# A change to a kernel

A Trainium2 kernel in raw Bass. Each change is traced through the code before it is run; then its result is given, and at the end why.

## The inputs

The reference program's inputs, by name, type and shape:

~~~text
x: float32 [1, 2048, 256]
ctx_1024: float32 [1, 1601, 256]
g_xattn: float32 [1]
g_ffn: float32 [1]
L0_xattn_Wq: float32 [256, 32]
L0_xattn_bq: float32 [32]
L0_xattn_Wk: float32 [256, 32]
L0_xattn_bk: float32 [32]
L0_xattn_Wv: float32 [256, 32]
L0_xattn_bv: float32 [32]
L0_xattn_Wo: float32 [32, 256]
L0_xattn_bo: float32 [256]
L0_ffn_router_w: float32 [256, 8]
L0_ffn_router_b: float32 [8]
L0_ffn_w1: float32 [8, 256, 1024]
L0_ffn_b1: float32 [8, 1024]
L0_ffn_w2: float32 [8, 1024, 256]
L0_ffn_b2: float32 [8, 256]
~~~

## The kernel

This version passes the check below. Parts that the changes do not touch are left out, as marked.

~~~python
from contextlib import ExitStack
import numpy as np
import concourse.bass as bass
from concourse import mybir
F32 = mybir.dt.float32
F32R = mybir.dt.float32r
BF16 = mybir.dt.bfloat16
U16 = mybir.dt.uint16
I32 = mybir.dt.int32
U32 = mybir.dt.uint32
ALU = mybir.AluOpType
ACT = mybir.ActivationFunctionType
AX = mybir.AxisListType
P = 128
S = 2048
D = 256
KEYS = 1601
NH = 8
HD = 4
E = 8
TOPK = 512
FF = 1024
EPS = 1e-5
SCALE = 1.0 / np.sqrt(np.float32(D / NH))
QT = S // P
NC = 4
CT = QT // NC
CW = CT * P
NKT = -(-KEYS // P)
FULLKT = KEYS // P
KREST = KEYS - FULLKT * P
HG = 4
NG = NH // HG
KB = [(0, 512), (512, 512), (1024, 512), (1536, KREST)]
NKB = len(KB) * NG
MAXW = 401
MAXSTEP = 400
QUARTERS = 4
UQ = 2
UW = UQ * P
PARTS = CT // UQ
PER_CHUNK = NG * PARTS
UNITS = NC * PER_CHUNK
TILES = UQ * 2 * QUARTERS
LEAD = 4
PROBS = 6
ROW_V = 28
KROW_M = 24
HALF_BITS = 15
DIGIT = 3
WAYS = 1 << DIGIT
STEPS = HALF_BITS // DIGIT
SPLIT_T = 8
BIG = 4096.0
KD = D // P
NF = FF // P
UP_BANKS = (3, 4, 7)
NT = TOPK // P
PAIRS = NF // 2
LAG = 2
STEPS_F = NF - LAG
DOWN = STEPS_F + NT
C_ID, C_LOW, C_GRP = 0, 128, 256
C_MASK = 384
C_HEAD = 389
C_PT = 391
C_ONE = C_PT + 2 * QT
C_ALL = C_ONE + 128
C_IOTA = C_ALL
C_END = C_IOTA + P
def constants():
# ... lines 72 to 89 left out
    c[:, C_IOTA:] = np.arange(P)[None, :]
    digits = np.arange(1, WAYS)[None, :] << (DIGIT * np.arange(STEPS - 1, -1, -1))[:, None]
    return c, np.ascontiguousarray(np.broadcast_to(digits.astype(np.float32)[None, :, :, None], (P, STEPS, WAYS - 1, E)))
def build(nc, x, ctxt, g_x, g_f, Wq, bq, Wk, bk, Wv, bv, Wo, bo, rw, rb, w1, b1, w2, b2, cf, cdigits, out, x2d):
    x_v = x.rearrange("o (p t) d -> (o p) t d", t=QT)
# ... lines 95 to 101 left out
    with es:
        def sb(name, shape, dt=F32):
            return es.enter_context(nc.sbuf_tensor(name, shape, dt))
        def sem(name):
            return es.enter_context(nc.semaphore(name))
        cst = sb("cst", [P, C_END])
        digits = sb("digits", [P, STEPS, WAYS - 1, E])
        ident = cst[:, C_ID:C_ID + P]
        ident_bf = sb("ident_bf", [P, P], BF16)
        low_bf = sb("low_bf", [P, P], BF16)
        ones_bf = sb("ones_bf", [P, P], BF16)
# ... lines 113 to 126 left out
        def ar(name, shape, dt=F32):
            return arena.enter_context(nc.sbuf_tensor(name, shape, dt))
        kpad = ar("kpad", [P, NG, 2, KEYS], BF16)
        vp = ar("vp", [P, NKT, NG, HG, 32])
        qrows = ar("qrows", [P, NG, S], BF16)
# ... lines 132 to 142 left out
        on = ar("on", [P, CT, NG, HG, HD])
# ... lines 144 to 167 left out
        with nc.sbuf_tensor("ctx_sb", [P, NKT, D], F32) as ctx_sb, nc.sbuf_tensor("ctxT", [P, KD, KEYS], F32) as ctxT:
            pass
        probs = ar("probs", [P, PROBS, HG, UW])
        x2 = ar("x2", [P, CT, D])
        x2T = ar("x2T", [P, KD, CW])
        onT = ar("onT", [NH * HD, CW])
        arena.close()
        toks = sb("toks", [P, NT, D])
        tokh = sb("tokh", [P, KD, TOPK], F32R)
        tokl = sb("tokl", [P, KD, TOPK], F32R)
        hf = sb("hf", [P, 2, TOPK])
        h1h = sb("h1h", [P, NF, TOPK], F32R)
        h1l = sb("h1l", [P, NF, TOPK], F32R)
        onehot = sb("onehot", [P, P, QT], BF16)
        hit = sb("hit", [P, QT, NT], BF16)
        dat_hit = sb("dat_hit", [P, QT, NT, 5], BF16)
        posi = sb("posi", [P, E * QT], I32)
        pos_tile = sb("pos_tile", [P, E * QT], I32)
        pos_row = sb("pos_row", [P, E * QT], BF16)
        biased = sb("biased", [P, NT, D])
        eo = sb("eo", [P, NT, D])
        rmax = sb("rmax", [P, QT])
        rex = sb("rex", [P, QT, E])
        rsum = sb("rsum", [P, QT])
        score = sb("score", [P, E, QT])
        byt = sb("byt", [P, QT, E])
        bits = sb("bits", [P, 2, QT, E], I32)
        high = sb("high", [P, QT, E], U16)
        rest = sb("rest", [P, 2, QT, E])
        low = sb("low", [P, QT, E], U16)
        ge = sb("ge", [P, WAYS - 1, QT, E], BF16)
        cand = sb("cand", [P, WAYS - 1, E], U16)
        met = sb("met", [P, 2, WAYS, E])
        tops = sb("tops", [P, 2, E])
        gteq = sb("gteq", [P, 2, E * QT], BF16)
        onesw = sb("onesw", [P, 2 * E * QT])
        runs = sb("runs", [P, 2, E, QT])
        offs = sb("offs", [P, 2, E])
        posr = sb("posr", [P, 2, E * QT])
        res = sb("res", [P, E, QT])
        dat = sb("dat", [P, E, QT, 5], BF16)
        gsum = sb("gsum", [P, NT])
        gall = sb("gall", [P, E, NT])
        idx_new = sb("idx_new", [P, NT], U32)
        idx_get = sb("idx_get", [P, NT], U32)
        idx_mid = sb("idx_mid", [P, NT], U32)
        idx_put = sb("idx_put", [P, NT], U32)
        ps = es.enter_context(nc.psum_tensor("ps", [P, 8, 512], F32))
        PV, JOB = 7, 2
        CTX_BANKS = (0, 1, 3, 6)
        job = ps[:, JOB, :]
        s_cst, s_wts, s_gate, s_rwts, s_b1, s_b2 = [sem(n) for n in ("consts_in", "weights_in", "gates_in", "router_in", "b1_in", "b2_in")]
        s_x = [sem(f"x_in{c}") for c in range(NC)]
        s_ctx = [sem(f"ctx_in{c}") for c in range(4)]
        s_zero, s_wrep, s_tg, s_bob, s_bf = [sem(n) for n in ("zeroed", "weights_spread", "tanh_done", "bo_scaled", "consts_cast")]
        s_biasp, s_bias = sem("bias_psum"), sem("bias_ready")
        s_ct, s_ctt, s_ctt1 = sem("ctx_transposed"), sem("ctx_taken_low_half"), sem("ctx_taken_high_half")
        s_kp = sem("k_projected")
        s_v, s_vp = sem("v_transposed"), sem("v_ready")
        s_st1, s_mv1, s_ve1, s_rs1, s_xn = [sem(n) for n in ("ln1_stats", "ln1_mean_var", "ln1_var_eps", "ln1_rstd", "ln1_out")]
        s_st2, s_mv2, s_ve2, s_rs2, s_x2 = [sem(n) for n in ("ln2_stats", "ln2_mean_var", "ln2_var_eps", "ln2_rstd", "ln2_out")]
        s_xb = sem("x_plus_bo")
        s_T, s_Tt, s_Q = sem("xn_transposed"), sem("xn_taken"), sem("q_projected")
        s_xf, s_c1, s_t1, s_c2, s_rows, s_kpad0, s_kpad1 = [sem(n) for n in (
            "qk_biased", "qk_high", "qk_rest", "qk_middle", "qk_rows", "k_padded_group0", "k_padded_group1")]
        s_nm, s_lgr = sem("max_negated"), sem("logits_taken")
        s_mm, s_mr, s_mp, s_mpl, s_qf = [sem(n) for n in ("max_scores", "max_reduced", "max_parts", "max_placed", "q_full")]
        s_sc, s_ex, s_pv, s_o = sem("scores"), sem("probs_ready"), sem("pv_done"), sem("o_taken")
        s_S, s_rec, s_on = sem("o_transposed"), sem("rowsum_inverse"), sem("o_normalised")
        s_N, s_Nt = sem("o_back"), sem("o_back_taken")
        s_wt = sem("wo_scaled")
        s_W, s_x1, s_X, s_Xt, s_R, s_lg = [sem(n) for n in ("wo_done", "x1_ready", "x2_transposed", "x2T_taken", "router_done", "logits")]
        s_out1, s_x2st = sem("x1_stored"), sem("x2_stored")
        s_b1p, s_b1t = sem("b1_transposed"), sem("b1_ready")
        s_dve = sem("vector_chain")
        s_rd, s_re, s_cmp, s_tot, s_gteq, s_rank = [sem(n) for n in (
            "router_shifted", "router_exp", "compared", "expert_counts", "above_and_equal", "ranks")]
        s_iota = sem("iota_spread")
        s_score, s_dat = sem("router_scores"), sem("score_parts")
        s_gat = [sem(f"rows_gathered{t}") for t in range(NT)]
        s_oh, s_sl, s_slt, s_idx, s_idxt = [sem(n) for n in ("onehots", "slots", "slots_taken", "indices", "indices_taken")]
        s_ip, s_im, s_ig = sem("put_indices"), sem("middle_indices"), sem("get_indices")
        s_tr, s_th, s_tl = sem("rows_transposed"), sem("rows_high"), sem("rows_low")
        s_w1in = [sem(f"w1_in_half{h}") for h in range(2)]
        s_w2in = [sem(f"w2_in_half{h}") for h in range(2)]
        s_w1h, s_w1l, s_w2h, s_w2l = [sem(n) for n in ("w1_high", "w1_low", "w2_high", "w2_low")]
        s_hit, s_dh = sem("slot_tiles_hit"), sem("slot_data")
        s_W1, s_hf, s_hh, s_hl = sem("up_done"), sem("h_ready"), sem("h_high"), sem("h_low")
        s_dn, s_bi, s_eo, s_put = sem("down_steps"), sem("b2_added"), sem("expert_out"), sem("rows_added")
        block = es.enter_context(nc.Block())
        def kt_rows(kt):
            return P if kt < FULLKT else KREST
        def at_least(eng, s, n):
            if isinstance(n, int) and n <= 0:
                return
            eng.wait_ge(s, n)
        def apart(eng, s, n):
            at_least(eng, s, n)
            if not isinstance(n, int):
                eng.nop(nofuse=True)
        def unit(u):
            c, r = divmod(u, PER_CHUNK)
            return c, r // PARTS, r % PARTS, r
        def tiles_by(u, i):
            if u == 0:
                return TILES + (tiles_by(1, -1) - TILES) * (i + 1) // (2 * NKT)
            return min(TILES * UNITS, TILES * (u + 1) + TILES * (i + 1 + 2 * LEAD) // (2 * NKT))
        def act_bank(n):
            return n % 3
        def dve_bank(n):
            return 3 + 2 * (n % 2)
        def band(p):
            return slice(64 * p, 64 * p + 64)
        PLACE = 10
        O_THIS, O_LAST, BACK_AT, WO_AT = (2, 4), (0, 4), (0, 7), ((0, 10), (0, 12))
        XN_AT, Q_AT = ((0, 9), (0, 11)), ((1, 3), (1, 6))
        X2_AT, ROUTER_AT = ((2, 6), (2, 8)), ((2, 10), (2, 12))
        LAST = NC - 1
        HALF_O, HALF_BACK, HALF_WO, HALF_B1, HALF_X2, HALF_ROUTER = [(UNITS - 1, k) for k in (2, 3, 5, 8, 10, 12)]
        def part_of(c, half):
            return c if c < LAST else LAST + half
        def o_part(c, g, half):
            return NG * c + g + (half if (c, g) == (LAST, 1) else 0)
        def part_tiles(c, half):
            return range(CT) if c < LAST else range(UQ * half, UQ * half + UQ)
        LN1_AT, LN2_AT = ((0, 0), (0, 1), (0, 2), (0, 3)), ((1, 2), (1, 3), (1, 4), (1, 5))
        FIRST_VALUES, FIRST_KEYS, FIRST_QUERIES = (2, 6, 10, 13), (3, 7), 11
        BLOCKS = [("k", j, 0) for j in range(4)] + [("q", 0, 0)] + [("k", j, 1) for j in range(4)] + [("q", 0, 1)]
        def rows_of(c, g):
            return BLOCKS.index(("q", 0, g)) + 1 if c == 0 else NKB + NG * c + g + 1
        def split_rest(eng, op, n, half, w):
            apart(eng, s_rows, n)
            apart(eng, s_c1, n + 1)
            apart(eng, s_xf, n + 1)
            op.tensor_tensor(t1[:, 0:w], xf[:, half, 0:w], c1[:, 0:w], ALU.add).then_inc(s_t1, 1)
        def split_rows(eng, op, n, w, dst):
            apart(eng, s_c2, n + 1)
            op.tensor_tensor(dst, t1[:, 0:w], c2[:, 0:w], ALU.add).then_inc(s_rows, 1)
# ... lines 306 to 329 left out
            def load_w1(e, half):
                a = FF // 2 * half
                sp.dma_start(w1raw[:, :, a:a + FF // 2], w1_v[:, e, :, a:a + FF // 2]).then_inc(s_w1in[half], 16)
            def load_w2(e, half):
                a = NF // 2 * half
                sp.dma_start(w2raw[:, a:a + NF // 2, :], w2_v[:, e, a:a + NF // 2, :]).then_inc(s_w2in[half], 16)
# ... lines 336 to 364 left out
        def _(pool):
# ... lines 366 to 373 left out
            def rstd(c, mv, rs, s_mv, s_ve, s_rs):
                pool.wait_ge(s_mv, c + 1)
                nc.gpsimd.tensor_scalar(rs, mv, EPS, None, ALU.add).then_inc(s_ve, 1)
                pool.wait_ge(s_ve, c + 1)
                nc.gpsimd.tensor_tensor(rs, rs, mhalfp[:, 0:rs.shape[1]], ALU.pow).then_inc(s_rs, 1)
            def rstd_1(c):
                rstd(c, mv1[:, CT * c:CT * c + CT, 1], rstd1[:, CT * c:CT * c + CT], s_mv1, s_ve1, s_rs1)
            def rstd_2(c, half=0):
                ts = part_tiles(c, half)
                rstd(part_of(c, half), mv2[:, ts[0]:ts[-1] + 1, 1], rstd2[:, ts[0]:ts[-1] + 1], s_mv2, s_ve2, s_rs2)
            def add_rb(c):
                pool.wait_ge(s_rwts, 64)
                pool.wait_ge(s_lgr, 2 * (c + 1))
                rows = lg[:, CT * c:CT * c + CT, :]
                nc.gpsimd.tensor_tensor(rows, rows, rbb[:, :].unsqueeze(1).to_broadcast([P, CT, E]), ALU.add).then_inc(s_lg, 1)
            def add_bo(c):
                apart(pool, s_xn, c + 1)
                nc.gpsimd.tensor_tensor(xs[:, bass.ts(c, CT), :], xs[:, bass.ts(c, CT), :],
                                        bob[:, :].unsqueeze(1).to_broadcast([P, CT, D]), ALU.add).then_inc(s_xb, 1)
            def add_wo(c):
                pool.wait_ge(s_xb, c + 1)
                pool.wait_ge(s_wt, 2 * (c + 1))
                rows = xs[:, CT * c:CT * c + CT, :]
                nc.gpsimd.tensor_tensor(rows, rows, x2[:, :, :], ALU.add).then_inc(s_x1, 1)
# ... lines 398 to 409 left out
            def ln1_apply(c):
                at_least(pool, s_T, KD * c)
                pool.wait_ge(s_rs1, c + 1)
                for t in range(CT):
                    n = CT * c + t
                    last = nc.gpsimd.tensor_scalar(xn[:, t, :], xs[:, n, :], mv1[:, n, 0:1], rstd1[:, n:n + 1],
                                                   ALU.subtract, ALU.mult)
                last.then_inc(s_xn, 1)
            def ln2_apply(c):
                at_least(pool, s_X, KD * c)
                pool.wait_ge(s_x2st, 16 * (c + 1))
                pool.wait_ge(s_rs2, c + 1)
                for t in range(CT):
                    last = nc.gpsimd.tensor_scalar(x2[:, t, :], xs[:, CT * c + t, :], mv2[:, t, 0:1], rstd2[:, t:t + 1],
                                                   ALU.subtract, ALU.mult)
                last.then_inc(s_x2, 1)
# ... lines 426 to 460 left out
            def gather(e):
                pool.wait_ge(s_idx, e + 1)
                if e > 0:
                    pool.wait_ge(s_tr, KD * e)
                    nc.gpsimd.tensor_copy(idx_get[:, :], idx_new[:, :]).then_inc(s_ig, 1)
                    pool.wait_ge(s_ig, e)
                for t in range(NT):
                    nc.gpsimd.indirect_dma_start(
                        out=toks[:, t, :], out_offset=None, in_=x2d,
                        in_offset=bass.IndirectOffsetOnAxis(ap=idx_get[:, t:t + 1], axis=0)).then_inc(s_gat[t], 16)
            def keep_put(e):
                at_least(pool, s_put, 16 * NT * e)
                apart(pool, s_im, e + 1)
                nc.gpsimd.tensor_copy(idx_put[:, :], idx_mid[:, :]).then_inc(s_ip, 1)
                apart(pool, s_ip, e + 1)
            def keep_mid(e):
                for t in range(NT):
                    pool.wait_ge(s_gat[t], 16 * (e + 1))
                nc.gpsimd.tensor_copy(idx_mid[:, :], idx_get[:, :]).then_inc(s_im, 1)
                apart(pool, s_im, e + 1)
            def scatter(e):
                for t in range(NT):
                    apart(pool, s_eo, NT * e + t + 1)
                    nc.gpsimd.indirect_dma_start(
                        out=out_rows, out_offset=bass.IndirectOffsetOnAxis(ap=idx_put[:, t:t + 1], axis=0),
                        in_=eo[:, t, :], in_offset=None, compute_op=ALU.add).then_inc(s_put, 16)
# ... lines 487 to 507 left out
        def _(act):
            def take(dst, src, s):
                return nc.scalar.activation(dst, src, ACT.Copy).then_inc(s, 1)
            def qk_bias(n, half, kind, g, w, bank, s_ready, cnt_ready):
                col = NG * (kind == "k") + g
                bias = biasqk[:, col:col + 1]
                act.wait_ge(s_ready, cnt_ready)
                at_least(act, s_t1, n)
                if isinstance(n, int) and n < len(BLOCKS):
                    at_least(act, s_v, len([b for b in BLOCKS[:max(n - 1, 0)] if b[0] == "k"]))
                mask = C_MASK + 2 * (kind == "k")
                nc.scalar.activation(c1[:, 0:w], ps[:, bank, 0:w], ACT.Identity, bias=biasneg[:, col:col + 1],
                                     scale=cst[:, mask:mask + 1]).then_inc(s_c1, 1)
                nc.scalar.activation(xf[:, half, 0:w], ps[:, bank, 0:w], ACT.Identity, bias=bias).then_inc(s_xf, 1)
            def take_v(j, g, bank=PV):
                tiles, w = (4, P) if j < 3 else (1, KREST)
                if (j, g) == (0, 0):
                    act.wait_ge(s_zero, 4)
                act.wait_ge(s_v, 4 * g + j + 1)
                for t in range(tiles):
                    last = nc.scalar.activation(vp[0:w, 4 * j + t, g, :, 0:HD],
                                                ps[0:w, bank, P * t:P * t + P].rearrange("p (h r) -> p h r", h=HG)[:, :, ROW_V:], ACT.Copy)
                last.then_inc(s_vp, 1)
            def split_middle(n, kind, w):
                at_least(act, s_rows, n)
                act.wait_ge(s_t1, n + 1)
                mask = C_MASK + 2 * (kind == "k") + 1
                nc.scalar.activation(c2[:, 0:w], t1[:, 0:w], ACT.Copy, scale=cst[:, mask:mask + 1]).then_inc(s_c2, 1)
            act.wait_ge(s_cst, 16)
            nc.scalar.activation(ident_bf[:, :], ident, ACT.Copy).then_inc(s_bf, 1)
            for j in range(4):
                act.wait_ge(s_ct, KD * j + 1)
# ... lines 540 to 545 left out
                if j == 2:
                    for k in range(KD):
                        act.wait_ge(s_T, k + 1)
                        take(xnT[:, k, :], ps[:, (JOB, PV)[k], :], s_Tt)
                if j >= 2:
                    take_v(j - 2, 0)
# ... lines 552 to 557 left out
            def pad_k1(j):
                lo, w = KB[j]
                act.wait_ge(s_rows, 5 + j + 1)
                for b in range(2):
                    last = nc.scalar.activation(kpad[:, 1, b, lo:lo + w], krows[:, j % 2, 0:w], ACT.Copy,
                                                scale=cst[:, C_HEAD + b:C_HEAD + b + 1])
                last.then_inc(s_kpad1, 1)
            taken = [0]
            def next_bank():
                taken[0] += 1
                return act_bank(taken[0] - 1)
# ... lines 569 to 578 left out
            def exp(u, kt, p):
                w = kt_rows(kt)
                step = NKT * u + kt
                act.wait_ge(s_sc, 2 * step + p + 1)
                if p == 0:
                    at_least(act, s_pv, step + 1 - PROBS)
                out_p = probs[0:w, step % PROBS, 2 * p:2 * p + 2, :].rearrange("p h q -> p (h q)")
                nc.scalar.activation(out_p, ps[0:w, next_bank(), :], ACT.Exp, scale=float(SCALE)).then_inc(s_ex, 1)
            def take_o(u):
                c, g, h, r = unit(u)
                act.wait_ge(s_pv, NKT * (u + 1))
                at_least(act, s_S, NG * (c - 1) + g + 1)
                take(osb[:, g, UW * h:UW * h + UW], ps[:, PV, 0:UW], s_o)
            def q_full(u):
                c, g, h, r = unit(u)
                act.wait_ge(s_mpl, u + 1)
                at_least(act, s_sc, 2 * NKT * (u + 1 - PER_CHUNK))
                take(qfull[:, g, UW * h:UW * h + UW], ps[:, next_bank(), 0:UW], s_qf)
            def scale_wo(c, half, bank):
                act.wait_ge(s_W, 2 * c + half + 1)
                act.wait_ge(s_x2st, 16 * (c + 1))
                at_least(act, s_X, KD * c)
                nc.scalar.activation(x2[:, 2 * half:2 * half + 2, :], ps[:, bank, :].rearrange("p (t d) -> p t d", d=D), ACT.Copy,
                                     scale=tg[:, 0:1]).then_inc(s_wt, 1)
            def take_N(c, half, bank):
                act.wait_ge(s_N, part_of(c, half) + 1)
                ts = part_tiles(c, half)
                a, b = P * ts[0], P * ts[-1] + P
                take(onT[:, a:b], ps[0:NH * HD, bank, a:b], s_Nt)
            def take_X(c, k, bank):
                act.wait_ge(s_X, KD * c + k + 1)
                take(x2T[:, k, :], ps[:, bank, :], s_Xt)
            def take_X_half(half, bank):
                act.wait_ge(s_X, KD * LAST + half + 1)
                take(x2T[:, :, UW * half:UW * half + UW], ps[:, bank, :].rearrange("p (k q) -> p k q", k=KD), s_Xt)
            def take_L(c, half, bank):
                act.wait_ge(s_R, 2 * c + half + 1)
                t = CT * c + UQ * half
                take(lg[:, t:t + UQ, :], ps[:, bank, 0:UQ * E].rearrange("p (t e) -> p t e", e=E), s_lgr)
            def take_xn(c, k, bank):
                act.wait_ge(s_T, KD * c + k + 1)
                take(xnT[:, k, :], ps[:, bank, :], s_Tt)
# ... lines 621 to 651 left out
            def w1_high(e, pair):
                a = 2 * P * pair
                act.wait_ge(s_w1in[pair // 2], 16 * (e + 1))
                act.wait_ge(s_w1l, PAIRS * (e - 1) + pair + 1)
                take(w1h[:, :, a:a + 2 * P], w1raw[:, :, a:a + 2 * P], s_w1h)
# ... lines 657 to 661 left out
            def rows_high(e):
                for k in range(KD):
                    act.wait_ge(s_tr, KD * e + k + 1)
                    take(tokh[:, k, :], ps[:, 1 + k, :], s_th)
# ... lines 666 to 685 left out
        def _(dve):
            chain = [0]
            def link(ins):
                chain[0] += 1
                ins.then_inc(s_dve, 1)
                dve.wait_ge(s_dve, chain[0])
# ... lines 692 to 718 left out
            def ln1_stats(c, t):
                if t == 0:
                    dve.wait_ge(s_x[c], 16)
                last = nc.vector.bn_stats(stats1[:, CT * c + t, :], xs[:, CT * c + t, :])
                if t == CT - 1:
                    last.then_inc(s_st1, 1)
            def ln1_aggr(c):
                dve.wait_ge(s_st1, c + 1)
                for t in range(CT * c, CT * c + CT):
                    last = nc.vector.bn_aggr(mv1[:, t, :], stats1[:, t, :])
                last.then_inc(s_mv1, 1)
            def ln1_apply_first():
                dve.wait_ge(s_rs1, 1)
                for t in range(CT):
                    last = nc.vector.tensor_scalar(xn[:, t, :], xs[:, t, :], mv1[:, t, 0:1], rstd1[:, t:t + 1], ALU.subtract, ALU.mult)
                last.then_inc(s_xn, 1)
            def ln2_stats(c, t):
                half = t // UQ if c == LAST else 0
                ts = part_tiles(c, half)
                if t == ts[0]:
                    dve.wait_ge(s_x1, part_of(c, half) + 1)
                last = nc.vector.bn_stats(stats2[:, t, :], xs[:, CT * c + t, :])
                if t == ts[-1]:
                    last.then_inc(s_st2, 1)
            def ln2_aggr(c, half=0):
                dve.wait_ge(s_st2, part_of(c, half) + 1)
                for t in part_tiles(c, half):
                    last = nc.vector.bn_aggr(mv2[:, t, :], stats2[:, t, :])
                last.then_inc(s_mv2, 1)
            def ln2_apply_half(half):
                dve.wait_ge(s_x2st, 16 * (LAST + 1))
                dve.wait_ge(s_rs2, LAST + half + 1)
                for t in part_tiles(LAST, half):
                    last = nc.vector.tensor_scalar(x2[:, t, :], xs[:, CT * LAST + t, :], mv2[:, t, 0:1], rstd2[:, t:t + 1], ALU.subtract, ALU.mult)
                last.then_inc(s_x2, 1)
            def split(n, half, w, mask, dst):
                split_rest(dve, nc.vector, n, half, w)
                dve.wait_ge(s_t1, n + 1)
                nc.vector.tensor_scalar(c2[:, 0:w], t1[:, 0:w], cst[:, C_MASK + mask + 1:C_MASK + mask + 2], None, ALU.mult).then_inc(s_c2, 1)
                split_rows(dve, nc.vector, n, w, dst)
            def take_ctx(j):
                w = KB[j][1]
                dve.wait_ge(s_ct, KD * j + 2)
                nc.vector.tensor_copy(ctxT[:, 1, 512 * j:512 * j + w], ps[:, CTX_BANKS[(KD * j + 1) % 4], 0:w]).then_inc(s_ctt1, 1)
# ... lines 763 to 790 left out
            def next_bank():
                taken[0] += 1
                return dve_bank(taken[0] - 1)
            def max_tile(n):
                u, j = divmod(n, TILES)
                t, a, kq = j // (2 * QUARTERS), j // QUARTERS % 2, j % QUARTERS
                dve.wait_ge(s_mm, n + 1)
                b = next_bank()
                nc.vector.tensor_reduce(mquart[:, u % 2, t, a, :, kq], ps[:, b:b + 2, 0:MAXW], AX.X, ALU.max).then_inc(s_mr, 1)
                if j == TILES - 1:
                    max_parts(u)
            def max_parts(u):
                dve.wait_ge(s_mr, TILES * (u + 1))
                at_least(dve, s_mpl, u)
                def spread(t, row):
                    return t[:, :, :, row].rearrange("p t (b a) -> p t a b", a=2)
                nc.vector.tensor_reduce(spread(mparts, KROW_M), mquart[:, u % 2, :, :, :, :], AX.X, ALU.max, negate=True)
                nc.vector.tensor_reduce(nmax[:, :, :].rearrange("p t (b a) -> p t a b", a=2), mquart[:, u % 2, :, :, :, :], AX.X, ALU.max,
                                        negate=True).then_inc(s_nm, 1)
                dve.wait_ge(s_nm, u + 1)
                nc.vector.tensor_tensor(mparts[:, :, :, KROW_M + 1], nmax[:, :, :], mparts[:, :, :, KROW_M], ALU.subtract).then_inc(s_mp, 1)
            def normalise(c, g, half, bank):
                n, ts = o_part(c, g, half), part_tiles(c, half) if g == 1 else range(CT)
                a, b = ts[0], ts[-1] + 1
                sums = ps[:, bank, :].rearrange("p (t h r) -> p t h r", t=CT, h=HG)
                dve.wait_ge(s_S, n + 1)
                nc.vector.reciprocal(rec[:, a:b, :], sums[:, a:b, :, HD]).then_inc(s_rec, 1)
                if g == 0:
                    at_least(dve, s_N, c)
                dve.wait_ge(s_rec, n + 1)
                nc.vector.tensor_tensor(on[:, a:b, g, :, :], sums[:, a:b, :, 0:HD],
                                        rec[:, a:b, :].unsqueeze(3).to_broadcast([P, b - a, HG, HD]), ALU.mult).then_inc(s_on, 1)
            def residual_half(half, bank):
                dve.wait_ge(s_W, 2 * LAST + half + 1)
                dve.wait_ge(s_xb, LAST + 1)
                t = CT * LAST + UQ * half
                nc.vector.scalar_tensor_tensor(xs[:, t:t + UQ, :], ps[:, bank, :].rearrange("p (t d) -> p t d", d=D), tg[:, 0:1], xs[:, t:t + UQ, :],
                                               ALU.mult, ALU.add).then_inc(s_x1, 1)
            def second_norm_half(half):
                for t in part_tiles(LAST, half):
                    ln2_stats(LAST, t)
                ln2_aggr(LAST, half)
                ln2_apply_half(half)
            def w1_low(e, pair):
                a = 2 * P * pair
                dve.wait_ge(s_w1h, PAIRS * e + pair + 1)
                nc.vector.tensor_tensor(w1l[:, :, a:a + 2 * P], w1raw[:, :, a:a + 2 * P],
                                        w1h[:, :, a:a + 2 * P].bitcast(F32), ALU.subtract).then_inc(s_w1l, 1)
            def w2_split(e, pair):
                f, n = 2 * pair, PAIRS * e + pair + 1
                dve.wait_ge(s_w2in[pair // 2], 16 * (e + 1))
                dve.wait_ge(s_dn, DOWN * (e - 1) + (DOWN if pair == PAIRS - 1 else f + 2))
                nc.vector.tensor_copy(w2h[:, f:f + 2, :], w2raw[:, f:f + 2, :]).then_inc(s_w2h, 1)
                dve.wait_ge(s_w2h, n)
                nc.vector.tensor_tensor(w2l[:, f:f + 2, :], w2raw[:, f:f + 2, :],
                                        w2h[:, f:f + 2, :].bitcast(F32), ALU.subtract).then_inc(s_w2l, 1)
            def take_L_half(half, bank):
                dve.wait_ge(s_R, 2 * LAST + half + 1)
                t = CT * LAST + UQ * half
                nc.vector.tensor_tensor(lg[:, t:t + UQ, :], ps[:, bank, 0:UQ * E].rearrange("p (t e) -> p t e", e=E),
                                        rbb[:, :].unsqueeze(1).to_broadcast([P, UQ, E]), ALU.add).then_inc(s_lg, 1)
            def take_b1(bank):
                dve.wait_ge(s_b1p, 1)
                nc.vector.tensor_copy(b1T[:, :], ps[:, bank, 0:E * NF]).then_inc(s_b1t, 1)
# ... lines 855 to 912 left out
            def search_step(n, src, thr_to):
                m = met[:, n % 2, :, :]
                link(nc.vector.tensor_tensor(cand[:, :, :], digits[:, n % STEPS, :, :],
                                             m[:, 0, :].unsqueeze(1).to_broadcast([P, WAYS - 1, E]), ALU.add))
                for a, b in ((0, SPLIT_T), (SPLIT_T, QT)):
                    nc.vector.tensor_tensor(ge[:, :, a:b, :], src[:, a:b, :].unsqueeze(1).to_broadcast([P, WAYS - 1, b - a, E]),
                                            cand[:, :, :].unsqueeze(2).to_broadcast([P, WAYS - 1, b - a, E]), ALU.is_ge).then_inc(s_cmp, 1)
                beside_counts(n)
                dve.wait_ge(s_tot, n + 1)
                link(nc.vector.scalar_tensor_tensor(m[:, 1:, :], ps[:, 1, 0:(WAYS - 1) * E].rearrange("p (w e) -> p w e", e=E), float(TOPK),
                                                    cand[:, :, :], ALU.is_ge, ALU.mult))
                link(nc.vector.tensor_reduce(thr_to, m.rearrange("p w e -> p e w"), AX.X, ALU.max))
            def beside_counts(n):
# ... lines 926 to 929 left out
                if n == 2:
                    link(nc.vector.tensor_scalar(rest[:, 0, :, :], bits[:, 1, :, :], 1.0, None, ALU.add))
                if n == STEPS - 1:
                    link(nc.vector.memset(met[:, STEPS % 2, 0, :], 1.0))
                if n == STEPS:
                    nc.vector.tensor_copy(dat[:, :, :, 0:2], cst[:, C_PT:C_PT + 2 * QT].rearrange("p (t j) -> p t j", j=2)
                                          .unsqueeze(1).to_broadcast([P, E, QT, 2]))
                if n == STEPS + 1:
                    link(nc.vector.memset(onesw[:, :].rearrange("p (n t) -> p n t", t=QT)[:, :, 0], 0.0))
            for n in range(STEPS):
                search_step(n, high, met[:, (n + 1) % 2, 0, :] if n < STEPS - 1 else tops[:, 0, :])
            def by_t(a):
                return a.unsqueeze(1).to_broadcast([P, QT, E])
            link(nc.vector.tensor_tensor(rest[:, 1, :, :], high[:, :, :], by_t(tops[:, 0, :]), ALU.subtract))
            link(nc.vector.scalar_tensor_tensor(rest[:, 1, :, :].rearrange("p t e -> p (t e)"), rest[:, 1, :, :].rearrange("p t e -> p (t e)"),
                                                float(1 << 16), rest[:, 0, :, :].rearrange("p t e -> p (t e)"), ALU.mult, ALU.add))
            link(nc.vector.tensor_scalar(low[:, :, :], rest[:, 1, :, :], 0.0, 65535.0, ALU.max, ALU.min))
            for n in range(STEPS, 2 * STEPS):
                search_step(n, low, met[:, (n + 1) % 2, 0, :] if n < 2 * STEPS - 1 else tops[:, 1, :])
            for j, op in enumerate((ALU.is_gt, ALU.is_equal)):
                nc.vector.tensor_tensor(gteq[:, j, :].rearrange("p (e t) -> p t e", t=QT), low[:, :, :], by_t(tops[:, 1, :]), op).then_inc(s_gteq, 1)
# ... lines 951 to 956 left out
            link(nc.vector.tensor_tensor(runs[:, :, :, :].rearrange("p j e t -> p (j e) t"),
                                         runs[:, :, :, :].rearrange("p j e t -> p (j e) t"),
                                         offs[:, :, :].rearrange("p j e -> p (j e)").unsqueeze(2).to_broadcast([P, 2 * E, QT]), ALU.add))
            link(nc.vector.scalar_tensor_tensor(posr[:, :, :].rearrange("p j n -> p (j n)"), runs[:, :, :, :].rearrange("p j e t -> p (j e t)"),
                                                BIG + 1.0, ge_flat, ALU.subtract, ALU.mult))
# ... lines 962 to 966 left out
            def onehots(e, q):
                if q == 0:
                    at_least(dve, s_sl, e)
                a, n = NT * q, QT * e + NT * q
                nc.vector.tensor_tensor(onehot[:, :, a:a + NT], iota_x[:, :, a:a + NT],
                                        pos_row[:, n:n + NT].unsqueeze(1).to_broadcast([P, P, NT]), ALU.is_equal).then_inc(s_oh, 1)
            def hits(e):
                at_least(dve, s_sl, e)
                nc.vector.tensor_tensor(hit[:, :, :], pos_tile[:, QT * e:QT * e + QT].unsqueeze(2).to_broadcast([P, QT, NT]),
                                        iota_b[:, 0:NT].unsqueeze(1).to_broadcast([P, QT, NT]), ALU.is_equal).then_inc(s_hit, 1)
                dve.wait_ge(s_hit, e + 1)
                nc.vector.tensor_tensor(dat_hit[:, :, :, :], dat[:, e, :, :].unsqueeze(2).to_broadcast([P, QT, NT, 5]),
                                        hit[:, :, :].unsqueeze(3).to_broadcast([P, QT, NT, 5]), ALU.mult).then_inc(s_dh, 1)
            ch = chain[0]
            def slots(e):
                dve.wait_ge(s_sl, e + 1)
                got = ps[:, 0, 0:5 * NT].rearrange("p (t j) -> p t j", j=5)
                if e > 1:
                    dve.wait_ge(s_ig, e - 1)
                with nc.allow_low_precision(reason="the sum of two whole numbers below 2048 is exact"):
                    nc.vector.tensor_reduce((idx_get if e == 0 else idx_new)[:, :], got[:, :, 0:2], AX.X, ALU.add).then_inc(s_idx, 1)
                nc.vector.tensor_reduce(gsum[:, :], got[:, :, 2:5], AX.X, ALU.add).then_inc(s_slt, 1)
                dve.wait_ge(s_slt, e + 1)
                nc.vector.tensor_scalar(gall[:, e, :], gsum[:, :], tg[:, 1:2], None, ALU.mult)
            def rows_low(e):
                for k in range(KD):
                    dve.wait_ge(s_th, KD * e + k + 1)
                    nc.vector.tensor_tensor(tokl[:, k, :], ps[:, 1 + k, :], tokh[:, k, :].bitcast(F32), ALU.subtract).then_inc(s_tl, 1)
# ... lines 995 to 1026 left out
        def _(pe):
            mm = nc.tensor.matmul
            pe.wait_ge(s_wrep, 1)
            for j in range(2 * NG):
                last = mm(job[:, j:j + 1], bqkr[:, j, :], cst[0:1, C_ONE:C_ONE + 1], start=True, stop=True)
            last.then_inc(s_biasp, 1)
            def k_project(j, g, bank, ks=range(KD)):
                lo, w = KB[j]
                pe.wait_ge(s_ctt, 4 if g else j + 1)
                pe.wait_ge(s_ctt1, 4 if g else j + 1)
                for k in ks:
                    last = mm(ps[:, bank, 0:w], wkr[:, k, g, :], ctxT[:, k, lo:lo + w], start=(k == 0), stop=(k == KD - 1))
                if k == KD - 1:
                    last.then_inc(s_kp, 1)
            def transpose_v(j, g, bank=PV):
                n = BLOCKS.index(("k", j, g))
                tiles, w = (4, P) if j < 3 else (1, KREST)
                pe.wait_ge(s_xf, n + 1)
                if g == 0:
                    at_least(pe, s_vp, j)
                for t in range(tiles):
                    last = nc.tensor.transpose(ps[0:w, bank, P * t:P * t + P], xf[:, n % 2, P * t:P * t + w], ident)
                last.then_inc(s_v, 1)
            def transpose_xn(c, k, bank):
                pe.wait_ge(s_xn, c + 1)
                for t in range(CT):
                    last = nc.tensor.transpose(ps[:, bank, P * t:P * t + P], xn[:, t, P * k:P * k + P], ident)
                last.then_inc(s_T, 1)
            def q_project(c, g, bank, ks=range(KD)):
                pe.wait_ge(s_Tt, KD * (c + 1))
                for k in ks:
                    last = mm(ps[:, bank, :], wqr[:, k, g, :], xnT[:, k, :], start=(k == 0), stop=(k == KD - 1))
                if k == KD - 1:
                    last.then_inc(s_Q, 1)
            for j in range(4):
                for k in range(KD):
                    n = KD * j + k
                    pe.wait_ge(s_ctx[j], 16)
                    at_least(pe, (s_ctt, s_ctt1)[k], j - 1)
                    for t in range(4 if j < 3 else 1):
                        w = kt_rows(4 * j + t)
                        last = nc.tensor.transpose(ps[:, CTX_BANKS[n % 4], P * t:P * t + w], ctx_sb[0:w, 4 * j + t, P * k:P * k + P],
# ... lines 1069 to 1075 left out
                if j == 2:
                    transpose_xn(0, 0, JOB)
                    transpose_xn(0, 1, PV)
                    pe.wait_ge(s_Tt, KD)
                if j >= 2:
                    transpose_v(j - 2, 0)
            pe.wait_ge(s_xf, 2)
            k_project(3, 0, 5)
            q_project(0, 0, JOB)
            transpose_v(2, 0)
            transpose_v(3, 0)
            act_readers, dve_readers = [], []
            def next_act(reader):
                n = len(act_readers)
                if n >= 3:
                    pe.wait_ge(*act_readers[n - 3])
                act_readers.append(reader)
                return act_bank(n)
            def next_dve(reader):
                n = len(dve_readers)
                if n >= 2:
                    pe.wait_ge(*dve_readers[n - 2])
                dve_readers.append(reader)
                return dve_bank(n)
            def max_tile(n):
# ... lines 1101 to 1112 left out
                for b in range(2):
                    last = mm(ps[:, bank + b, 0:MAXW], qrows[band(b), g, q:q + P], kpad[band(b), g, a, lo:lo + MAXW], start=True, stop=True)
                last.then_inc(s_mm, 1)
            def place_max(u):
                c, g, h, r = unit(u)
                q = CW * c + UW * h
                pe.wait_ge(s_mp, u + 1)
                bank = next_act((s_qf, u + 1))
                mm(ps[:, bank, 0:UW], ident_bf[:, :], qrows[:, g, q:q + UW], start=True, stop=False, skip_group_check=True)
                for t in range(UQ):
                    last = mm(ps[:, bank, P * t:P * t + P], mparts[:, t, :, :].rearrange("p h r -> p (h r)"), ident_bf[:, :],
                              start=False, stop=True, skip_group_check=True)
                last.then_inc(s_mpl, 1)
            def scores(u, kt, p):
                c, g, h, r = unit(u)
                w = kt_rows(kt)
                bank = next_act((s_ex, 2 * (NKT * u + kt) + p + 1))
                for b in range(2):
                    last = mm(ps[0:w, bank, UW * b:UW * b + UW], kpad[band(p), g, b, P * kt:P * kt + w],
                              qfull[band(p), g, UW * h:UW * h + UW], start=True, stop=True)
                last.then_inc(s_sc, 1)
            def pv(u, kt):
                c, g, h, r = unit(u)
                w = kt_rows(kt)
                step = NKT * u + kt
                pe.wait_ge(s_ex, 2 * (step + 1))
                if kt == 0:
                    at_least(pe, s_o, u)
                for hh in range(HG):
                    last = mm(ps[32 * hh:32 * hh + 32, PV, 0:UW], vp[0:w, kt, g, hh, :], probs[0:w, step % PROBS, hh, :],
                              start=(kt == 0), stop=(kt == NKT - 1))
                last.then_inc(s_pv, 1)
            def transpose_o(c, g, half, bank):
                n = PER_CHUNK * c + PARTS * (g + 1)
                pe.wait_ge(s_o, n - 1 + half if (c, g) == (LAST, 1) else n)
                for t in part_tiles(c, half) if g == 1 else range(CT):
                    last = nc.tensor.transpose(ps[:, bank, P * t:P * t + P], osb[:, g, P * t:P * t + P], ident)
                last.then_inc(s_S, 1)
            def transpose_back(c, half, bank):
                pe.wait_ge(s_on, o_part(c, 1, half) + 1)
                for t in part_tiles(c, half):
                    last = nc.tensor.transpose(ps[0:NH * HD, bank, P * t:P * t + P],
                                               on[:, t, :, :, :].rearrange("p g h d -> p (g h d)"), ident)
                last.then_inc(s_N, 1)
            def wo(c, half, bank):
                pe.wait_ge(s_Nt, part_of(c, half) + 1)
                for t in range(UQ * half, UQ * half + UQ):
                    last = mm(ps[:, bank, D * (t % 2):D * (t % 2) + D], onT[:, P * t:P * t + P], wo_sb[:, :], start=True, stop=True)
                last.then_inc(s_W, 1)
            def transpose_x2(c, k, bank):
                pe.wait_ge(s_x2, c + 1)
                for t in range(CT):
                    last = nc.tensor.transpose(ps[:, bank, P * t:P * t + P], x2[:, t, P * k:P * k + P], ident)
                last.then_inc(s_X, 1)
            def transpose_x2_half(half, bank):
                pe.wait_ge(s_x2, LAST + half + 1)
                for k in range(KD):
                    for i, t in enumerate(part_tiles(LAST, half)):
                        last = nc.tensor.transpose(ps[:, bank, UW * k + P * i:UW * k + P * i + P], x2[:, t, P * k:P * k + P], ident)
                last.then_inc(s_X, 1)
            def route(out_t, t):
                for k in range(KD):
                    last = mm(out_t, x2T[:, k, P * t:P * t + P], rw_sb[:, k, :], start=(k == 0), stop=(k == KD - 1))
                return last
            def router(c, half, bank):
                pe.wait_ge(s_Xt, KD * LAST + half + 1 if c == LAST else KD * (c + 1))
                for i in range(UQ):
                    last = route(ps[:, bank, E * i:E * i + E], UQ * half + i)
                last.then_inc(s_R, 1)
# ... lines 1182 to 1218 left out
                        pv(u, kt - 2)
                    elif u > 0:
                        pv(u - 1, NKT - 2 + kt)
                    if kt == PLACE and u + 1 < UNITS:
                        place_max(u + 1)
                    if (r, kt) == O_THIS:
                        transpose_o(c, 0, 0, next_dve((s_on, NG * c + 1)))
                    if c > 0 and (r, kt) == O_LAST:
                        transpose_o(c - 1, 1, 0, next_dve((s_on, NG * c)))
                    if c > 0 and (r, kt) == BACK_AT:
                        transpose_back(c - 1, 0, next_act((s_Nt, c)))
                    if c > 0 and (r, kt) in WO_AT:
                        half = WO_AT.index((r, kt))
                        wo(c - 1, half, next_act((s_wt, 2 * (c - 1) + half + 1)))
                    if c + 1 < NC and (r, kt) in XN_AT:
                        k = XN_AT.index((r, kt))
                        transpose_xn(c + 1, k, next_act((s_Tt, KD * (c + 1) + k + 1)))
                    if c + 1 < NC and (r, kt) in Q_AT:
                        k = Q_AT.index((r, kt))
                        q_project(c + 1, k, next_act((s_xf, NKB + NG * (c + 1) + k + 1)))
                    if c > 0 and (r, kt) in X2_AT:
                        k = X2_AT.index((r, kt))
                        transpose_x2(c - 1, k, next_act((s_Xt, KD * (c - 1) + k + 1)))
                    if c > 0 and (r, kt) in ROUTER_AT:
                        half = ROUTER_AT.index((r, kt))
                        router(c - 1, half, next_act((s_lgr, 2 * (c - 1) + half + 1)))
                    if (u, kt) == HALF_O:
                        transpose_o(LAST, 1, 0, next_dve((s_on, o_part(LAST, 1, 0) + 1)))
                    if (u, kt) == HALF_BACK:
                        transpose_back(LAST, 0, next_act((s_Nt, LAST + 1)))
                    if (u, kt) == HALF_WO:
                        wo(LAST, 0, next_dve((s_x1, LAST + 1)))
                    if (u, kt) == HALF_B1:
                        pe.wait_ge(s_b1, 16)
                        nc.tensor.transpose(ps[:, next_dve((s_b1t, 1)), 0:E * NF], b1_sb[:, :],
                                            cst[0:E * NF, C_ID:C_ID + E * NF]).then_inc(s_b1p, 1)
                    if (u, kt) == HALF_X2:
                        transpose_x2_half(0, next_act((s_Xt, KD * LAST + 1)))
                    if (u, kt) == HALF_ROUTER:
                        router(LAST, 0, next_dve((s_lg, LAST + 1)))
            for k in range(NKT - 2, NKT):
                pv(UNITS - 1, k)
            pe.wait_ge(s_ex, 2 * NKT * UNITS)
            for reader in act_readers[-3:] + dve_readers[-2:]:
                pe.wait_ge(*reader)
            transpose_o(LAST, 1, 1, 3)
            transpose_back(LAST, 1, 4)
            wo(LAST, 1, 5)
            transpose_x2_half(1, 0)
            router(LAST, 1, 2)
            for n in range(2 * STEPS):
                for t in range(QT):
                    if t % SPLIT_T == 0:
                        pe.wait_ge(s_cmp, 2 * n + t // SPLIT_T + 1)
                    last = mm(ps[:, 1, 0:(WAYS - 1) * E], ones_bf[:, :], ge[:, :, t, :], start=(t == 0), stop=(t == QT - 1))
                last.then_inc(s_tot, 1)
            pe.wait_ge(s_gteq, 2)
            mm(ps[:, 3, 0:2 * P], low_bf[:, :], gteq[:, :, :].rearrange("p j n -> p (j n)"), start=True, stop=False, skip_group_check=True)
            mm(ps[:, 3, P:2 * P], ones_bf[:, :], gteq[:, 0, :], start=False, stop=True, skip_group_check=True).then_inc(s_rank, 1)
            pe.wait_ge(s_dat, 4)
            def fill_slots(e):
                pe.wait_ge(s_dh, e + 1)
                at_least(pe, s_slt, e)
                for t in range(QT):
                    if t % NT == 0:
                        pe.wait_ge(s_oh, QT // NT * e + t // NT + 1)
                    last = mm(ps[:, 0, 0:5 * NT], onehot[:, :, t], dat_hit[:, t, :, :].rearrange("p s j -> p (s j)"),
                              start=(t == 0), stop=(t == QT - 1))
                last.then_inc(s_sl, 1)
            def transpose_rows(e):
                at_least(pe, s_tl, KD * e)
                for t in range(NT):
                    pe.wait_ge(s_gat[t], 16 * (e + 1))
                    for k in range(KD):
                        last = nc.tensor.transpose(ps[:, 1 + k, P * t:P * t + P], toks[:, t, P * k:P * k + P], ident)
                        if t == NT - 1:
                            last.then_inc(s_tr, 1)
            fill_slots(0)
            fill_slots(1)
            transpose_rows(0)
            def up(e, f):
                n = NF * e + f
                pe.wait_ge(s_w1h, PAIRS * e + f // 2 + 1)
                pe.wait_ge(s_w1l, PAIRS * e + f // 2 + 1)
                at_least(pe, s_hf, n - 2)
                terms = [(w, r, k) for k in range(KD) for w, r in ((w1h, tokh), (w1l, tokh), (w1h, tokl))]
                for m, (w, r, k) in enumerate(terms):
                    if f == 0:
                        pe.wait_ge(s_tl if r is tokl else s_th, KD * e + k + 1)
                    last = mm(ps[:, UP_BANKS[f % 3], :], w[:, k, P * f:P * f + P], r[:, k, :], start=(m == 0), stop=(m == len(terms) - 1))
                last.then_inc(s_W1, 1)
            def down(e, f, t):
                out_t = ps[:, 5 + t // 2, D * (t % 2):D * (t % 2) + D]
                for m, (h, w) in enumerate(((h1h, w2h), (h1h, w2l), (h1l, w2h))):
                    last = mm(out_t, h[:, f, P * t:P * t + P], w[:, f, :], start=(f == 0 and m == 0 and t % 2 == 0),
                              stop=(f == NF - 1 and m == 2), skip_group_check=True)
                return last
            def down_ready(e, f):
                pe.wait_ge(s_w2h, PAIRS * e + f // 2 + 1)
                pe.wait_ge(s_w2l, PAIRS * e + f // 2 + 1)
                pe.wait_ge(s_hl, NF * e + f + 1)
            for e in range(E):
                for f in range(NF):
                    up(e, f)
                    if f == NF - 1 and e + 1 < E:
                        transpose_rows(e + 1)
                    if f >= LAG:
                        down_ready(e, f - LAG)
                        if f == LAG:
                            at_least(pe, s_bi, NT * e)
                        for t in range(NT):
                            last = down(e, f - LAG, t)
                        last.then_inc(s_dn, 1)
                    if f == NF - 2 and e + 2 < E:
                        fill_slots(e + 2)
                for f in range(NF - LAG, NF):
                    down_ready(e, f)
                for t in range(NT):
                    for f in range(NF - LAG, NF):
                        last = down(e, f, t)
                    last.then_inc(s_dn, 1)
INS = ["x", "ctx_1024", "g_xattn", "g_ffn", "L0_xattn_Wq", "L0_xattn_bq", "L0_xattn_Wk", "L0_xattn_bk", "L0_xattn_Wv",
       "L0_xattn_bv", "L0_xattn_Wo", "L0_xattn_bo", "L0_ffn_router_w", "L0_ffn_router_b", "L0_ffn_w1", "L0_ffn_b1",
       "L0_ffn_w2", "L0_ffn_b2"]
def kernel(**inputs):
    import concourse.bacc as bacc
    from concourse.bass_utils import run_bass_kernel_spmd
    nc = bacc.Bacc("TRN2", target_bir_lowering=False, num_devices=1)
    arrays = {f"in_{n}": np.ascontiguousarray(inputs[n]) for n in INS}
    arrays["in_consts"], arrays["in_digits"] = constants()
    args = [nc.dram_tensor(n, a.shape, mybir.dt.from_np(a.dtype), kind="ExternalInput").ap() for n, a in arrays.items()]
    out = nc.dram_tensor("out", (1, S, D), F32, kind="ExternalOutput").ap()
    x2d = nc.dram_tensor("x2_rows", (S, D), F32, kind="Internal").ap()
    build(nc, *args, out, x2d)
    r = run_bass_kernel_spmd(nc, [arrays], core_ids=[0])
    return r.results[0]["out"]
~~~

## The check

Each version is built for the chip and then run in the instruction-level simulator with its race detector on. The run must end, and the outputs must be finite and agree with the reference within bounds. A version can fail by a data race, a semaphore race, a deadlock, NaN or inf, wrong values, a read of memory that it has not written, or a refusal by the build. The simulator fills memory that was never written with NaN and refuses most reads of bytes that still belong to an earlier tile. The race detector takes semaphore waits and drains, with what follows from them, as order. Queue order serves between TensorE's matmuls and transposes, except in the row-tile case below; on another engine it does not order a compute instruction's write after an earlier compute instruction's read, whatever the distance. It also counts as data races, when nothing orders them, two engines on one PSUM bank and 32-partition quadrant, reads included; two matmuls from different row tiles of one tiling mode into one bank and quadrant; and two Pool instructions in which different Q7 cores both read or both write the same 16 partitions, the cores being counted from each operand's start partition. A wait on an engine's compute instruction covers its earlier compute instructions. Most reads of SBUF or PSUM bytes last written under another tensor's name are refused, padding included.

## Change 1, to the kernel above

~~~diff
--- before.py
+++ after.py
@@ -213,7 +213,7 @@
         idx_mid = sb("idx_mid", [P, NT], U32)
         idx_put = sb("idx_put", [P, NT], U32)
         ps = es.enter_context(nc.psum_tensor("ps", [P, 8, 512], F32))
-        PV, JOB = 7, 2
+        PV, JOB, SPARE = 7, 2, 7
         CTX_BANKS = (0, 1, 3, 6)
         job = ps[:, JOB, :]
         s_cst, s_wts, s_gate, s_rwts, s_b1, s_b2 = [sem(n) for n in ("consts_in", "weights_in", "gates_in", "router_in", "b1_in", "b2_in")]
@@ -1261,20 +1261,30 @@
             pe.wait_ge(s_ex, 2 * NKT * UNITS)
             for reader in act_readers[-3:] + dve_readers[-2:]:
                 pe.wait_ge(*reader)
+            def keep_busy(n):
+                for _ in range(n):
+                    mm(ps[:, SPARE, :], ident_bf[:, :], kpad[:, 0, 0, 0:512], start=True, stop=True)
             transpose_o(LAST, 1, 1, 3)
+            keep_busy(3)
             transpose_back(LAST, 1, 4)
+            keep_busy(3)
             wo(LAST, 1, 5)
+            keep_busy(16)
             transpose_x2_half(1, 0)
+            keep_busy(3)
             router(LAST, 1, 2)
+            keep_busy(13)
             for n in range(2 * STEPS):
                 for t in range(QT):
                     if t % SPLIT_T == 0:
                         pe.wait_ge(s_cmp, 2 * n + t // SPLIT_T + 1)
                     last = mm(ps[:, 1, 0:(WAYS - 1) * E], ones_bf[:, :], ge[:, :, t, :], start=(t == 0), stop=(t == QT - 1))
                 last.then_inc(s_tot, 1)
+                keep_busy(9 if n == STEPS - 1 else 5)
             pe.wait_ge(s_gteq, 2)
             mm(ps[:, 3, 0:2 * P], low_bf[:, :], gteq[:, :, :].rearrange("p j n -> p (j n)"), start=True, stop=False, skip_group_check=True)
             mm(ps[:, 3, P:2 * P], ones_bf[:, :], gteq[:, 0, :], start=False, stop=True, skip_group_check=True).then_inc(s_rank, 1)
+            keep_busy(15)
             pe.wait_ge(s_dat, 4)
             def fill_slots(e):
                 pe.wait_ge(s_dh, e + 1)
@@ -1293,8 +1303,12 @@
                         last = nc.tensor.transpose(ps[:, 1 + k, P * t:P * t + P], toks[:, t, P * k:P * k + P], ident)
                         if t == NT - 1:
                             last.then_inc(s_tr, 1)
+                    if e == 0:
+                        keep_busy(3)
             fill_slots(0)
+            keep_busy(6)
             fill_slots(1)
+            keep_busy(4)
             transpose_rows(0)
             def up(e, f):
                 n = NF * e + f
~~~

### Trace

1. The diff, in order.
 - `PV, JOB, SPARE = 7, 2, 7`: a new name for PSUM bank 7, also PV's bank and the third of `UP_BANKS`.
 - `keep_busy(n)`: n matmuls into `ps[:, 7, :]`, stationary `ident_bf`, moving `kpad[:, 0, 0, 0:512]`. No wait, no increment.
 - Tail calls: 3 after `transpose_o`, 3 after `transpose_back`, 16 after `wo`, 3 after `transpose_x2_half`, 13 after `router`.
 - Search loop: 5 per step, 9 at n = 4.
 - 15 after the rank matmuls.
 - In `transpose_rows`, 3 after each t when e == 0; 6 after `fill_slots(0)`; 4 after `fill_slots(1)`.
 No semaphore count, shape or allocation changes.

2. Operand legality. `ident_bf` is [128, 128] BF16 and the moving slice is [128, 512] BF16, both in SBUF. The output is [128, 512] F32 = 2048 bytes, exactly one bank. `start=True, stop=True` makes each matmul its own group. The Trainium skill's PSUM page allows one bank of 512 fp32 columns per matmul. Legal.

3. Does bank 7 still have a reader at the first call? The last reader in the attention part is `take_o(15)`: `take(osb[...], ps[:, PV, 0:UW], s_o)`. UNITS = 4·4 = 16. Just before the first `keep_busy(3)`, `transpose_o(LAST, 1, 1, 3)` waits on `s_o` for n - 1 + half, with n = 4·3 + 2·2 = 16, so 16 - 1 + 1 = 16. `take_o(15)` is the sixteenth increment. Closed by `pe.wait_ge(s_o, n - 1 + half ...)`.

4. Does another engine use bank 7 during the tail and the search? The printed tail uses banks 3, 4, 5, 0 and 2; the search uses bank 1, rank uses 3, `fill_slots` uses 0 and `transpose_rows` uses 1 and 2. The alternating banks `act_bank` are 0 to 2, and `dve_bank` gives 3 and 5, with +1 for the max tiles, so 6 at most. Bank 7 next appears in `up(0, 2)` with `UP_BANKS[2]`, again TensorE. Its reader waits for `s_W1`, after every filler. The fillers use all 128 rows, so they are not small row tiles of one tiling mode, and TensorE queue order serves against `up`. An accumulation left open in bank 7? `pv` closed with `stop=(kt == NKT - 1)`, and `up(0, 2)` opens with `start=(m == 0)`. Nothing is lost.

5. Do fillers disturb other accumulation? They sit between groups, never inside one: after `last.then_inc(s_tot, 1)`, after the `s_rank` matmul, and after `last.then_inc(s_sl, 1)`. In `transpose_rows` they separate transposes of banks 1 and 2 and touch only bank 7. A `first_mm` clears only its own bank, so this is harmless.

6. Can they deadlock? They wait for nothing, so they delay PE only. All counts on `s_tot`, `s_sl` and `s_tr` are unchanged. No hang.

7. Who writes the moving operand? `kpad[:, 0, 0, 0:512]` is group 0, half 0, keys 0 to 511. The group 0 writer is in the left-out lines; `scores` and the max tiles already read these columns on PE in both bands, `kpad[band(p), g, b, ...]`, before the tail. For the tail calls the operand is thus written and ordered on PE. `ident_bf` was already read by `place_max` and is an `sb` tensor outside the arena, so its bytes stay.

8. How long does `kpad` live? It is made by `ar(...)`, the first `ar` line printed, directly after `def ar`. `arena.close()` then frees the region, and the next allocation is `toks = sb("toks", [P, NT, D])`. A stack of scoped allocations hands `toks` the address where the arena began, which is that of `kpad`. Per partition, `kpad` takes 2·2·1601·2 = 12808 bytes; the filler slice is its bytes 0 to 1023. `toks` takes 4·256·4 = 4096 bytes, and `toks[:, 0, :]` is bytes 0 to 1023. The filler operand and `toks[:, 0, :]` coincide. `tokh` begins at byte 4096, past the slice, so `toks` at t = 0 is the only later writer of these bytes among the tensors allocated here.

9. When is `toks[:, 0, :]` first written? In `gather(0)`: `pool.wait_ge(s_idx, e + 1)` asks for 1, then `indirect_dma_start(out=toks[:, t, :], ...)`. `s_idx` reaches 1 in `slots(0)`, after `dve.wait_ge(s_sl, e + 1)`, also 1. `s_sl` reaches 1 at the last matmul of `fill_slots(0)`.

10. Which fillers does that chain cover? A wait on a TensorE instruction covers its earlier ones, so the tail calls (3, 3, 16, 3, 13), the search calls and the 15 after rank all finish before the gather may write. Those are safe. Search trips: n = 0 reads 5 times, n = 4 reads 9 times, n = 9 reads 5 times, all ahead of `fill_slots(0)`. Closed by `last.then_inc(s_sl, 1)`.

11. Is `keep_busy(6)` after `fill_slots(0)` covered? It is issued after the matmul that increments `s_sl` to 1. The chain `s_sl` = 1, `s_idx` = 1, gather t = 0 contains no later PE event, and `gather(0)` skips its `s_tr` wait because e == 0. Six reads of bytes 0 to 1023 on PE therefore face a DMA write of the same bytes with no order either way. Being likely faster than the gather gives no order.

12. Are the 4 after `fill_slots(1)` ordered? `fill_slots(1)` waits `s_dh` >= 2, `s_slt` >= 1 and `s_oh`; all come from DVE and none from the gather's completion. PE first waits on `s_gat[0]` inside `transpose_rows(0)`, after these four. They are unordered too.

13. The fillers inside `transpose_rows(0)`. At t = 0, `pe.wait_ge(s_gat[t], 16)` has passed, so the DMA has landed and order is fine. But the bytes were last written under the name `toks` and are read as `kpad`, which the check refuses. That is a second certain fault, later on the machine: the gather must write before this read can happen. From t = 1 to 3 it is the same.

14. Could values go wrong apart from that? Bank 7 results are overwritten by `up(0, 2)` with `start=True` before anything reads them, so no numeric effect reaches the output.

15. Weighing. Bank 7, groups, counts and operand rules close. The fault is the lifetime of `kpad`: the six fillers after `fill_slots(0)`, and the four after `fill_slots(1)`, read the bytes that `gather(0)` writes through `toks[:, 0, :]`, with only `s_sl` = 1 before the write. This missing order holds on every schedule and is met when the first gather lands. The read under another name in `transpose_rows(0)` comes after that gather. The forecast is a data race, with the read of another tensor's bytes as the runner-up.

Verdict before the run: it fails with a data race (chance of passing: 4 in 100).

### Result

The version failed with a data race.

~~~text
RaceCondition: Single-core race (core 0)
WRITE(toks) without proper synchronization with prior op READ(kpad) which is PE instruction #2764, but this WRITE is only synchronized with PE instructions through #2758. The current op is SDMA packets on SWDGE queue 0 (qPoolDynamic) engines 0,1,2,3,4,5,6,7,8,9,10,11,12,13,14,15 (#0 on engine 0).
Prior Instruction I-8033 :  PE Matmult out=[dt.float32@ps_set+3584:[[4096, 128], [1, 512]]] in=[dt.bfloat16@kpad_set:[[6404, 128], [1, 512]], dt.bfloat16@ident_bf_set:[[128, 128], [1, 128]]] start_tensor_calc=True stop_tensor_calc=True tile_size=(128, 128) tile_position=(0, 0) 
Current Instruction I-424 :  PL DMACopy out=[dt.float32@toks_set:[[1024, 128], [1, 256]]] in=[dt.float32@x2_rows_set:[[256, 2048], [1, 256]], dt.uint32@idx_get_set:[[4, 128], [1, 1]], R[Pool_last_index_422]] queue=qPoolDynamic mode=Copy oob_is_err=True cce_op=AluOpType.bypass single_packet=False ant_dge_precooked=False  update:S[rows_gathered0]+=16
~~~

## Trying a fix

Step 11 found it: PE #2758 ends `fill_slots(0)`, and `keep_busy(6)` adds #2759 to #2764, whose `kpad` reads the `toks` write does not wait for. Steps 12 and 13 name the same slip. Fillers after `fill_slots(0)` need an operand outside the closed arena; `ge` has one.

~~~diff
--- before.py
+++ after.py
@@ -1262,7 +1262,9 @@
             for reader in act_readers[-3:] + dve_readers[-2:]:
                 pe.wait_ge(*reader)
-            def keep_busy(n):
+            early = kpad[:, 0, 0, 0:512]
+            late = ge[:, 0:4, :, :].rearrange("p w t e -> p (w t e)")
+            def keep_busy(n, moving=early):
                 for _ in range(n):
-                    mm(ps[:, SPARE, :], ident_bf[:, :], kpad[:, 0, 0, 0:512], start=True, stop=True)
+                    mm(ps[:, SPARE, :], ident_bf[:, :], moving, start=True, stop=True)
             transpose_o(LAST, 1, 1, 3)
             keep_busy(3)
@@ -1305,9 +1307,9 @@
                             last.then_inc(s_tr, 1)
                     if e == 0:
-                        keep_busy(3)
+                        keep_busy(3, late)
             fill_slots(0)
-            keep_busy(6)
+            keep_busy(6, late)
             fill_slots(1)
-            keep_busy(4)
+            keep_busy(4, late)
             transpose_rows(0)
             def up(e, f):
~~~

The late fillers read `ge[:, 0:4, :, :]`, 4·16·8 = 512 BF16 columns. PE already read them at search step 9, after `s_cmp` reached 20, and no printed line writes `ge` later. The `kpad` reads left all precede `s_sl` = 1, so both the race and the hidden read of `toks` bytes as `kpad` go. Counts and space stay. The risk is a left-out line that reuses `ge`, which is unlikely. Chance of passing: 90 in 100.

The patched version passed the check.

The pass confirms that the late fillers no longer conflict with `toks`; it was not run on a chip. The patch cures the fault, adds no wait and keeps every filler. It gives up only the single operand: the late fillers stream the search's comparison bits from `ge`. That no left-out line rewrites `ge` was a guess; the pass shows only that no such write is unordered with these reads. The hunk inside `transpose_rows` was not tested alone. The printed lines show no other place to mend.

## Why change 1 failed

The rule is the checker's: a write after another engine's read must be ordered after it by semaphore waits or drains, and a semaphore covers nothing that its engine issues after the signalling instruction.

Before the change, the printed PE lines read `kpad` last in the attention part, ahead of the matmul that signals `s_sl`, so that count protected them.

By the code, a chip's output would not be harmed. The fillers only read these bytes, their bank 7 results have no reader, and `up(0, 2)` starts bank 7 with `start=(m == 0)`, which overwrites. This was not run on a chip.

The trace in hindsight. The forecast was right. Step 11 decided it, on the address overlap that step 8 inferred from allocation order; the message confirms that the tensors conflict. Steps 9 and 10 hold too. Step 7 leaned on left-out lines for the group 0 writer of `kpad`. Step 13 is wrong for t = 3 where it carries "order is fine" over to it: those three fillers come after both `s_tr` increments, which are all that `gather(1)` awaits from `transpose_rows(0)`, so its write of `toks[:, 0, :]` is not ordered after their reads. The race in step 12, this one and the refusal foreseen in step 13 were not seen, because the check stopped at the first pair. The patched version has none of them: its later fillers read `ge`, and the `kpad` reads that stay are those that step 10 found covered.

To carry over. When matmuls are added only to keep TensorE busy, check that their operands outlive the arena they came from, and whether the semaphore that releases the next owner of those bytes is signalled before or after the added reads.
